# A change to a kernel

A Trainium2 kernel in raw Bass. Each change is traced through the code before it is run; then its result is given, and at the end why.

## The inputs

The reference program's inputs, by name, type and shape:

~~~text
x: float32 [8, 128, 128]
cond_1024: float32 [8, 128]
fside_Bx1x1024x16_0: float32 [8, 1, 128, 16]
L0_cond_router_W: float32 [256, 8]
L0_cond_router_bias: float32 [8]
L0_cond_w1: float32 [128, 256]
L0_cond_w3: float32 [128, 256]
L0_cond_w2: float32 [256, 128]
L0_cond_W1e: float32 [8, 128, 128]
L0_cond_W2e: float32 [8, 128, 128]
L0_ffn_router_w: float32 [8, 128]
L0_ffn_w1: float32 [128, 1536]
L0_ffn_w2: float32 [1536, 128]
L1_cond_W_z: float32 [128, 128]
L1_cond_U_z: float32 [128, 128]
L1_cond_C_z: float32 [128, 128]
L1_cond_b_z: float32 [128]
L1_cond_W_r: float32 [128, 128]
L1_cond_U_r: float32 [128, 128]
L1_cond_C_r: float32 [128, 128]
L1_cond_b_r: float32 [128]
L1_cond_W: float32 [128, 128]
L1_cond_U: float32 [128, 128]
L1_cond_C: float32 [128, 128]
L1_cond_b: float32 [128]
L1_ffn_W1: float32 [8, 128, 512]
L1_ffn_b1: float32 [8, 512]
L1_ffn_W2: float32 [8, 512, 128]
L1_ffn_b2: float32 [8, 128]
L1_ffn_gate_w: float32 [128, 8]
L1_ffn_gate_b: float32 [8]
L1_ffn_temperature: float32 []
L2_cond_W: float32 [128, 128]
L2_cond_fc_bias: float32 [128]
L2_ffn_gate_w: float32 [128, 8]
L2_ffn_gate_b: float32 [8]
L2_ffn_w1: float32 [8, 128, 512]
L2_ffn_b1: float32 [8, 512]
L2_ffn_w2: float32 [8, 512, 128]
L2_ffn_b2: float32 [8, 128]
L3_cond_Wx: float32 [128, 128]
L3_cond_Wh: float32 [128, 128]
L3_cond_b: float32 [128]
L3_ffn_P_w: float32 [64, 128]
L3_ffn_U1: float32 [12, 64]
L3_ffn_U2: float32 [12, 64]
L3_ffn_U3: float32 [12, 64]
L3_ffn_W1: float32 [12, 512, 128]
L3_ffn_W2: float32 [12, 128, 512]
L3_ffn_b2: float32 [12, 128]
~~~

## The kernel

This version passes the check below. Parts that the changes do not touch are left out, as marked.

~~~python
from contextlib import ExitStack
import concourse.bass as bass
from concourse import mybir
F32 = mybir.dt.float32
F32R = mybir.dt.float32r
ALU = mybir.AluOpType
ACT = mybir.ActivationFunctionType
AX = mybir.AxisListType
P = 128
B, T, D = 8, 128, 128
CT = 32
CHUNKS = T // CT
N = CT * B
TILES = N // P
E = 8
E3 = 12
NR3 = 3
F = 512
Q = F // P
R = 16
DA = 64
LU = E * Q // 2
# ... lines 23 to 30 left out
HOLD = 4
MID_SLOT = 7
REST_C = 4
GRU_SLOT = L0_UNITS.index(("F", 5, 0)) + 5
def layer_units(stream, k, first=0, last=LU):
    return [(stream, i, k) for i in range(first, last)]
UNITS = L0_UNITS[:-HOLD] + layer_units("A", 0) + L0_UNITS[-HOLD:]
# ... lines 38 to 41 left out
SLOTS = len(UNITS) + 2
AT = {u: n for n, u in enumerate(UNITS)}
A_START = AT["A", 0, 0]
C3 = AT["A", 0, CHUNKS - 1]
SIG_SLOT = [AT["C", 5, k] + 5 for k in range(CHUNKS)]
SIG_SLOT[2] = AT["C", 5, CHUNKS - 1] + 1
SIG_LATE = SIG_SLOT[1]
GELU_AGAIN = AT["F", 5, 1], A_START - 2
UP_HI_SLOTS = [8, 9] + [14 + e for e in range(E - 2)], [A_START + 4 + 2 * e for e in range(E)]
W1_SLOTS = [AT[stream, i, k] for k in (1, 2) for stream, i in zip("AAABBB", (7, 9, 11, 7, 9, 11))]
def unit(n):
    return UNITS[n] if 0 <= n < len(UNITS) else ("", 0, 0)
def fills_y(u):
    return u[0] in "CF" and u[:2] != ("C", 0) or u[0] in "AB" and u[1] % 2 == 1
DOWNS = [n for n, u in enumerate(UNITS) if fills_y(u)]
def gru_steps(n):
    if n >= A_START:
        return [n - A_START + CT] if n - A_START < (CHUNKS - 1) * CT else []
    return []
def beat(n, quarter):
    g = 4 * (n - GRU_SLOT) + quarter
    if not GRU_SLOT <= n < A_START or g // 3 >= CT or g % 3 == 2:
        return None, None
    return (g // 3, None) if g % 3 == 0 else (None, g // 3)
def rnn_steps(n):
    return [2 * (n - C3), 2 * (n - C3) + 1] if C3 <= n < C3 + CT else []
L3_SCORE, L3_DW, W2_SLOT = [C3 + CT // 2 + i for i in (0, 8, 6)]
POOL_FIRST = [0, 1, 2, 4]
W2_LATE = 6
B2_STEP = 12
L3_WIDE = 8
AHEAD = [C3 + CT - 3 + j for j in range(E3 // 2)]
def x_early(n):
    stream, i, k = unit(n)
    return [("logits0", k)] if (stream, i) == ("A", 0) else [("logits1", k)] if (stream, i) == ("B", 0) else []
def x_mid(n):
    names = [(name, unit(n - lag)[2]) for name, lag, place in (
        ("c", 4, ("C", 5)), ("f", 4, ("F", 5)), ("logits", 5, ("C", 5)), ("sum0", 3, ("A", LU - 1)),
        ("sum1", 3, ("B", LU - 1))) if unit(n - lag)[:2] == place]
    return names
def x_late(n):
    names = [("mid", m) for m in range(3) if n == MID_SLOT + m // 2]
    names += [("zp", unit(n - 3)[2])] if unit(n - 3)[:2] == ("A", LU - 1) else []
    names += [("mid", 3)] if n == MID_SLOT + 4 else []
    names += [("score", 0)] if n == L3_SCORE else []
    return names
X = []
for n in range(SLOTS):
    X += x_early(n) + x_mid(n) + x_late(n)
X += [("sum1", CHUNKS - 1)]
L3_UPS = [(e, q) for e in range(L3_WIDE) for q in range(Q)]
L3_UPS += [(e, 2 * half + h) for half in range(2) for h in range(2) for e in range(L3_WIDE, E3)]
L3_STEPS_FIRST = (1 + L3_UPS.index((E3 - 1, 1))) // 3
M_PRO, M_L3 = 2, 2
Y_L3 = 2 * E3 // 4
def m_of(*name):
    return M_PRO + X.index(name)
U0_L3 = len(UNITS)
Y0_L3 = len(DOWNS)
M0_L3 = M_PRO + len(X)
def routed(l, k):
    return 2 * k + l + 1 + ((l, k) == (1, CHUNKS - 1))
def at(start, n):
    return slice(start, start + n)
def made_by_act(n):
    return sum(stream in "FAB" or stream == "C" and i > 1 for stream, i, c in UNITS[:n + 1])
class OwnOrder:
    def __init__(self, engine, sem):
        self.engine, self.sem, self.n = engine, sem, 0
    def __call__(self, instruction):
        instruction.then_inc(self.sem, 1)
        self.n += 1
        self.engine.wait_ge(self.sem, self.n)
def adaln_ffn_program(nc, a, out):
    with ExitStack() as ctx:
        def sb(name, shape, dtype=F32, scope=ctx):
            return scope.enter_context(nc.sbuf_tensor(name, shape, dtype))
        def parts(name, shape):
            return sb(name + "_hi", shape, F32R), sb(name + "_lo", shape, F32R)
        def psum(name):
            return ctx.enter_context(nc.psum_tensor(name, [P, 512], F32))
        def sem(name):
            return ctx.enter_context(nc.semaphore(name))
        ident = sb("ident", [P, P])
# ... lines 126 to 134 left out
        b2 = [sb(f"l{l}_b2", [P, D], F32R) for l in (1, 2)]
# ... lines 136 to 152 left out
        x3 = sb("x3", [P, T * B])
        x_in = x3[:, :].rearrange("p (b d) -> p b d", b=B)
        x1 = sb("x1", [P, T * B])
# ... lines 156 to 161 left out
        acc_a = sb("acc_a", [P, TILES, D])
        acc_b = sb("acc_b", [P, TILES, D])
# ... lines 164 to 169 left out
        NG = TILES * NR3 * E3
# ... lines 171 to 248 left out
        combT_a = sb("combT_a", [P, N], F32R)
        combT_b = sb("combT_b", [P, N], F32R)
        mix_parts = sb("mix_parts", [P, TILES, 32], F32R)
        pair_w = sb("pair_w", [P, 4 * D], F32R)
        dw1 = nc.dram_tensor("dw1", (CHUNKS, E3, N), F32, kind="Internal").ap()
        U = [psum("U0"), psum("U1")]
        Y = [psum("Y0"), psum("Y1")]
        M = [psum("M0"), psum("M1")]
        ZR = psum("ZR")
        HH = psum("HH")
        ident_made, consts = sem("ident_made"), sem("consts")
        ld_first, ld_l0f = sem("ld_first"), sem("ld_l0f")
        ld_x, ld_small, ld_l0, ld_late = sem("ld_x"), sem("ld_small"), sem("ld_l0"), sem("ld_late")
        ld_w13, ld_bias, third_ready = sem("ld_w13"), sem("ld_bias"), sem("third_ready")
        ld_up, ld_dn = (sem("ld_l1_up"), sem("ld_l2_up")), (sem("ld_l1_dn"), sem("ld_l2_dn"))
        ld_w1, ld_w2 = sem("ld_w1"), [sem(f"ld_w2_{third}") for third in range(E3 // 4)]
        u_full = sem("u_full")
        x_turned, x_first, x_rest = sem("x_turned"), sem("x_first"), sem("x_rest")
        y_full, y_free = sem("y_full"), sem("y_free")
        m_full, m_free = sem("m_full"), sem("m_free")
        e_full, ga_full, gd_full = sem("e_full"), sem("ga_full"), sem("gd_full")
        l3_hid = sem("l3_hid")
        set_up = sem("set_up")
        l0_sig, silu_done = sem("l0_sig"), sem("silu_done")
        gru_zr, gru_gates, gru_rh = sem("gru_zr"), sem("gru_gates"), sem("gru_rh")
        gru_hh, gru_cand, gru_h, gru_keep = sem("gru_hh"), sem("gru_cand"), sem("gru_h"), sem("gru_keep")
        l1_split, z_scaled, pre_full, l2_gelu = sem("l1_split"), sem("z_scaled"), sem("pre_full"), sem("l2_gelu")
        up_hi, up_split = sem("up_hi"), (sem("l1_up_split"), sem("l2_up_split"))
        pair_ready, gru_scaled, b2_ready = sem("pair_ready"), sem("gru_scaled"), sem("b2_ready")
        w1_turned, w1_hi, w1_split, w2_hi = sem("w1_turned"), sem("w1_hi"), sem("w1_split"), sem("w2_hi")
        w2_turned, w2_split = sem("w2_turned"), sem("w2_split")
        zeros, scaled_odd = sem("zeros"), sem("scaled_odd")
        soft_gap, soft_tanh, comb_ready = sem("soft_gap"), sem("soft_tanh"), sem("comb_ready")
        combT_ready = sem("combT_ready")
        dw_stored, dw_loaded, weighted_full = sem("dw_stored"), sem("dw_loaded"), sem("weighted_full")
        scaled_hi, scaled_all = sem("scaled_hi"), sem("scaled_all")
        l3_hid_hi, l3_hid_all = sem("l3_hid_hi"), sem("l3_hid_all")
        relu_done = sem("relu_done")
        rnn_pre, rnn_h = sem("rnn_pre"), sem("rnn_h")
        l3_consts, l3_ready, out_done = sem("l3_consts"), sem("l3_ready"), sem("out_done")
        dve_own, pool_own = sem("dve_own"), sem("pool_own")
        W13_LOADS, L0_LOADS, L0F_LOADS, W1_LOADS, W2_LOADS = 2, 3, 2, 4, 4
        first_loads = [
            (cond[:, :], a["cond_1024"]),
            (rows[:, 0:E], a["L0_cond_router_bias"].unsqueeze(0)),
            (rows[:, E:2 * E], a["L1_ffn_gate_b"].unsqueeze(0)),
            (rows[:, 2 * E:3 * E], a["L2_ffn_gate_b"].unsqueeze(0)),
            (rows[:, 3 * E:], a["L1_ffn_temperature"].unsqueeze(0)),
            (l0_rw[:, :, :], a["L0_cond_router_W"].rearrange("(h d) e -> d h e", h=2)),
            (l0f_rw_in[:, :], a["L0_ffn_router_w"]),
        ]
        small_loads = [
            (gru_c[:, 0:D], a["L1_cond_C_z"]),
            (gru_c[:, D:2 * D], a["L1_cond_C_r"]),
            (gru_c[:, 2 * D:], a["L1_cond_C"]),
            (cond_pair[0:B, :], a["cond_1024"]),
            (cond_pair[32:40, :], a["cond_1024"]),
            (pair_bias[:, 0:D], a["L1_cond_b_z"].unsqueeze(0).to_broadcast([40, D])),
            (pair_bias[:, D:2 * D], a["L1_cond_b_r"].unsqueeze(0).to_broadcast([40, D])),
            (pair_bias[:, 2 * D:3 * D], a["L1_cond_b"].unsqueeze(0).to_broadcast([40, D])),
            (pair_bias[:, 3 * D:], a["L2_cond_fc_bias"].unsqueeze(0).to_broadcast([40, D])),
# ... lines 310 to 329 left out
        def b2_raw(l, part, parts=1):
            return l3_up_turned[:, l, part * D:(part + parts) * D]
# ... lines 332 to 334 left out
        FIRST, SMALL, LATE = len(first_loads), len(small_loads) + len(address_loads), len(late_loads)
        def low_of(j):
            return (scaled_all, POOL_FIRST.index(j) + 1) if j in POOL_FIRST else (scaled_odd, (j - 1) // 2)
        def bank_of(*name):
            return M[m_of(*name) % 2]
        block = ctx.enter_context(nc.Block())
        @block.sync
        def _(sp):
# ... lines 343 to 364 left out
            for dst, src in bias_loads:
                sp.dma_start(dst, src).then_inc(ld_bias, 16)
            sp.wait_ge(u_full, AT["A", LU - 1, CHUNKS - 1] + 1)
            for third in range(E3 // 4):
                for b in range(W2_LOADS):
# ... lines 370 to 372 left out
            def spread_weights(c):
                sp.wait_ge(comb_ready, 2 * CHUNKS + c + (c > 0))
                for b in range(P // 32):
                    sp.dma_start(dw1[c, :, :].rearrange("e (i b t) -> e i b t", i=TILES, t=32)[:, :, b, :],
                                 turned[at(b * 32, E3), :, :]).then_inc(dw_stored, 16)
                sp.wait_ge(dw_stored, 16 * (P // 32) * (c + 1))
                if c:
                    sp.wait_ge(weighted_full, c * (E3 // 2))
                else:
                    sp.wait_ge(u_full, AT["B", 0, CHUNKS - 1] + 1)
                sp.dma_start(l3_bc[:, :, :].rearrange("p e n -> p (e n)"),
                             dw1[c, :, :].rearrange("e n -> (e n)").unsqueeze(0).to_broadcast([P, N * E3])).then_inc(dw_loaded, 16)
            spread_weights(0)
            for c in range(CHUNKS):
                if c < CHUNKS - 1:
                    spread_weights(c + 1)
                for i in range(TILES):
                    sp.wait_ge(y_free, Y0_L3 + c * Y_L3 + (i + 1) * E3 // 4)
                    for b in range(P // CT):
                        sp.dma_start(out[i * (P // CT) + b, c * CT:(c + 1) * CT, :],
                                     acc_a[b * CT:(b + 1) * CT, i, :]).then_inc(out_done, 16)
            sp.wait_ge(out_done, CHUNKS * B * 16)
        @block.gpsimd
        def _(pool):
# ... lines 397 to 427 left out
            for t, n in ((earlier8, E), (earlier12, E3)):
                pool.affine_select(out=t[:, :, :], in_=t[:, :, :], compare_op=ALU.is_gt, fill=0.0,
                                   base=0, pattern=[[1, n], [-1, n]], channel_multiplier=0).then_inc(consts, 1)
            pool.wait_ge(m_free, m_of("mid", 1) + 1)
            pool.wait_ge(zeros, 6)
            own(nc.gpsimd.tensor_tensor(out=pair_bias[:, 3 * D:], in0=pair_bias[:, 3 * D:], in1=cond_pair[:, :], op=ALU.add))
# ... lines 434 to 447 left out
            def gru_keep_of(step):
                h = h_gru[:, at((step - 1) % (2 * CT) * B, B)]
                if step:
                    pool.wait_ge(gru_h, step)
                pool.wait_ge(gru_gates, 2 * step + 2)
                own(nc.gpsimd.tensor_scalar(zh[:, :], zr_s[:, 0, :], -0.5, 0.5, ALU.mult, ALU.add))
                nc.gpsimd.tensor_tensor(out=keep[:, :], in0=zh[:, :], in1=h, op=ALU.mult).then_inc(gru_keep, 1)
            def b2_part(l, part):
                if (l, part) == (0, 0):
                    pool.wait_ge(ld_bias, 16 * len(bias_loads))
                rounded = [b2_raw(l, 2 + side).bitcast(F32R) for side in range(2)]
                if part < 2:
                    own(nc.gpsimd.tensor_copy(rounded[part], b2_raw(l, part)))
                if part == 2:
                    own(nc.gpsimd.tensor_tensor(out=b2_raw(l, 1), in0=b2_raw(l, 1), in1=rounded[1].bitcast(F32), op=ALU.subtract))
                if part == 3:
                    nc.gpsimd.tensor_tensor(out=b2[l][:, :], in0=rounded[0].bitcast(F32), in1=b2_raw(l, 1), op=ALU.add).then_inc(b2_ready, 1)
            for step in range(T):
                gru_keep_of(step)
# ... lines 467 to 471 left out
            def scaled_low(c, j):
                pool.wait_ge(scaled_hi, c * (E3 // 2) + j + 1)
                if c == 0:
                    pool.wait_ge(y_full, DOWNS.index(AT["B", 2 * j + 1, CHUNKS - 1]) + 1)
                source = weighted if c else l3_weighted
                nc.gpsimd.tensor_tensor(out=scaled[1][:, 2 * j:2 * j + 2, :].rearrange("p e n -> p (e n)"),
                                        in0=source[:, j % 2, :],
                                        in1=scaled[0][:, 2 * j:2 * j + 2, :].rearrange("p e n -> p (e n)"),
                                        op=ALU.subtract).then_inc(scaled_all, 1)
            def hidden_low(c, half):
                pool.wait_ge(l3_hid_hi, 2 * c + half + 1)
                nc.gpsimd.tensor_tensor(out=hid3[1][:, half, :], in0=gated[:, half, :], in1=hid3[0][:, half, :],
                                        op=ALU.subtract).then_inc(l3_hid_all, 1)
# ... lines 485 to 494 left out
        def _(sc):
            sc.wait_ge(ident_made, 1)
            nc.scalar.activation(table[:, :], ident[:, 0:1], ACT.Tanh)
            def load_small(loads):
                for dst, src in loads:
                    sc.dma_start(dst, src).then_inc(ld_small, 16)
            sc.wait_ge(zeros, 1)
            load_small(small_loads[:9])
            def sigmoid_c():
                sc.wait_ge(m_free, M_PRO)
                nc.scalar.activation(sig_a[:, 0:T * B // P * E], score[:, 0:T * B // P * E], ACT.Sigmoid).then_inc(l0_sig, 1)
            def mid_copies(n):
                if n == MID_SLOT + 1:
                    m = bank_of("mid", 0)
                    sc.wait_ge(m_full, m_of("mid", 0) + 1)
                    nc.scalar.activation(l2_uT[:, :], m[:, 0:P], ACT.Copy)
                    nc.scalar.activation(l2_wT[:, :], m[:, P:2 * P], ACT.Copy).then_inc(m_free, 1)
                if n == MID_SLOT + 2:
                    m = bank_of("mid", 2)
                    sc.wait_ge(m_full, m_of("mid", 2) + 1)
                    sc.wait_ge(m_free, m_of("mid", 1) + 1)
                    nc.scalar.activation(b1T[:, :], m[:, 0:2 * E * Q], ACT.Copy)
                    nc.scalar.activation(l3_uT[:, :], m[0:DA, 256:256 + NR3 * E3], ACT.Copy).then_inc(m_free, 1)
# ... lines 518 to 521 left out
            def gru_gates_of(step):
                sc.wait_ge(gru_zr, 2 * step + 1)
                nc.scalar.activation(zr_s[:, 1, :], HH[:, at(step % CT * B, B)], ACT.Tanh, scale=0.5).then_inc(gru_gates, 1)
                sc.wait_ge(gru_zr, 2 * step + 2)
                nc.scalar.activation(zr_s[:, 0, :], ZR[:, at(step % CT * B, B)], ACT.Tanh, scale=0.5).then_inc(gru_gates, 1)
            def gru_cand_of(step):
                sc.wait_ge(gru_hh, step + 1)
                nc.scalar.activation(cand[:, :], HH[:, at(N + step % CT * B, B)], ACT.Tanh).then_inc(gru_cand, 1)
            def rnn_step(step):
                sc.wait_ge(rnn_pre, step + 1)
                nc.scalar.activation(h3[:, at((step + 1) * B, B)], ZR[:, at(step % CT * B, B)], ACT.Tanh,
                                     bias=rnn_b[:, 0:1]).then_inc(rnn_h, 1)
# ... lines 534 to 550 left out
            def square_l0(n):
                stream, i, k = unit(n)
                if stream == "F":
                    sc.wait_ge(relu_done, k * 6 + i + 1)
                    nc.scalar.activation(gated[:, n % 4, :], relu[:, i % 2, :], ACT.Square).then_inc(ga_full, 1)
            def sigmoid_l0(n):
                if n in SIG_SLOT:
                    sc.wait_ge(m_free, m_of("logits", SIG_SLOT.index(n)) + 1)
                    nc.scalar.activation(sig_a[:, 0:TILES * E], score[:, 0:TILES * E], ACT.Sigmoid).then_inc(l0_sig, 1)
            def table_of(func):
                nc.scalar.activation(table[:, :], ident[:, 0:1], func)
            def softmax_tanh(count, n, r=R12):
                sc.wait_ge(soft_gap, count)
                nc.scalar.activation(r[1][:, 0:n], r[5][:, 0:n], ACT.Tanh, scale=0.5).then_inc(soft_tanh, 1)
            def routing(n):
                for l, stream in enumerate("AB"):
                    if unit(n - 1)[:2] == (stream, 0):
                        softmax_tanh(routed(l, unit(n - 1)[2]), TILES * E)
                if n == L3_SCORE + 2:
                    softmax_tanh(2 * CHUNKS, TILES * NR3 * E3, R3)
            def l2_input(n):
                if unit(n - 4)[:2] == ("A", LU - 1):
                    k = unit(n - 4)[2]
                    sc.wait_ge(pre_full, k + 1)
                    nc.scalar.activation(l2_in[:, :], bank_of("zp", k)[:, 0:N], ACT.Gelu).then_inc(l2_gelu, 1)
            def up_high(n):
                for l in range(2):
                    if n not in UP_HI_SLOTS[l]:
                        continue
                    e = UP_HI_SLOTS[l].index(n)
                    if e == 0:
                        sc.wait_ge(ld_up[l], 16)
                        if l == 1:
                            sc.wait_ge(y_full, DOWNS.index(AT["C", 5, CHUNKS - 1]) + 1)
                    nc.scalar.activation(up[l][0][:, e, :], (l1_up_raw, l2_up_raw)[l][:, e, :], ACT.Copy).then_inc(up_hi, 1)
            def scaled_first_high(j):
                sc.wait_ge(weighted_full, j + 1)
                sc.wait_ge(u_full, AT["B", 2 * j + 1, CHUNKS - 1] + 1)
                nc.scalar.activation(scaled[0][:, 2 * j:2 * j + 2, :].rearrange("p e n -> p (e n)"), l3_weighted[:, j % 2, :],
                                     ACT.Copy).then_inc(scaled_hi, 1)
            def l3_high(n):
                if n - 1 in AHEAD:
                    scaled_first_high(AHEAD.index(n - 1))
                if n in W1_SLOTS:
                    e = W1_SLOTS.index(n)
                    sc.wait_ge(w1_turned, e + 1)
                    nc.scalar.activation(l3_up[0][:, e, :], l3_up_turned[:, e, :], ACT.Copy).then_inc(w1_hi, 1)
                if 0 <= n - 1 - W2_SLOT < E3:
                    e = n - 1 - W2_SLOT
                    sc.wait_ge(w2_turned, e + 1)
                    nc.scalar.activation(l3_dn[0][:, e, :, :], l3_dn_turned[:, e, :, :], ACT.Copy).then_inc(w2_hi, 1)
# ... lines 602 to 651 left out
            def idle(*_):
                pass
            def scaled_high(c, j):
                sc.wait_ge(weighted_full, c * (E3 // 2) + j + 1)
                nc.scalar.activation(scaled[0][:, 2 * j:2 * j + 2, :].rearrange("p e n -> p (e n)"), weighted[:, j % 2, :],
                                     ACT.Copy).then_inc(scaled_hi, 1)
# ... lines 658 to 681 left out
        def _(dve):
            own = OwnOrder(dve, dve_own)
            v = nc.vector
            def tt(out, in0, in1, op):
                return v.tensor_tensor(out=out, in0=in0, in1=in1, op=op)
            def ts(out, in0, s1, op0, s2=None, op1=None):
                if op1 is None:
                    return v.tensor_scalar(out, in0, s1, None, op0)
                return v.tensor_scalar(out, in0, s1, s2, op0, op1)
            def stt(out, in0, scalar, in1, op0, op1):
                return v.scalar_tensor_tensor(out=out, in0=in0, scalar=scalar, in1=in1, op0=op0, op1=op1)
            def grp(t, g, n):
                return t[:, 0:g * n].rearrange("p (g n) -> p g n", g=g)
            def over(t, g, n):
                return t[:, 0:g].unsqueeze(2).to_broadcast([P, g, n])
            def by_tile(bank):
                return bank[:, 0:TILES * D].rearrange("p (i d) -> p i d", i=TILES)
            def rank_compare(scores, g, n, room, parts=range(3)):
                s = grp(scores, g, n)
                ca, cb = [t[:, 0:g * n * n].rearrange("p (g a b) -> p g a b", g=g, a=n) for t in room]
                other = s.unsqueeze(2).to_broadcast([P, g, n, n])
                mine = s.unsqueeze(3).to_broadcast([P, g, n, n])
                earlier = earlier8 if n == E else earlier12
                if 0 in parts:
                    own(tt(ca, other, mine, ALU.is_gt))
                if 1 in parts:
                    own(tt(cb, other, mine, ALU.is_equal))
                if 2 in parts:
                    own(tt(cb, cb, earlier[:, :, :].unsqueeze(1).to_broadcast([P, g, n, n]), ALU.mult))
            def rank_mask_top(g, n, k, room, r=R12, parts=range(2)):
                score, sig_a, sig_b, rank, mask, gap, top, den = r
                ca, cb = [t[:, 0:g * n * n].rearrange("p (g a b) -> p g a b", g=g, a=n) for t in room]
                if 0 in parts:
                    own(tt(ca, ca, cb, ALU.add))
                if 1 in parts:
                    own(v.tensor_reduce(out=grp(rank, g, n), in_=ca, axis=AX.X, op=ALU.add))
                    own(ts(mask[:, 0:g * n], rank[:, 0:g * n], k - 0.5, ALU.is_lt))
            def top_mask(scores, g, n, k, room):
                rank_compare(scores, g, n, room)
                rank_mask_top(g, n, k, room)
            def softmax_gaps(g, n, r=R12):
                score, sig_a, sig_b, rank, mask, gap, top, den = r
                own(v.tensor_reduce(out=top[:, 0:g], in_=grp(score, g, n), axis=AX.X, op=ALU.max))
                tt(grp(gap, g, n), grp(score, g, n), over(top, g, n), ALU.subtract).then_inc(soft_gap, 1)
            def softmax_terms(count, g, n, r=R12):
                m = g * n
                score, sig_a, sig_b, rank, mask, gap, top, den = r
                dve.wait_ge(soft_tanh, count)
                own(ts(sig_b[:, 0:m], sig_a[:, 0:m], -1.0, ALU.mult, 1.0, ALU.add))
                own(v.reciprocal(sig_b[:, 0:m], sig_b[:, 0:m]))
                own(stt(sig_a[:, 0:m], sig_a[:, 0:m], 1.0, sig_b[:, 0:m], ALU.add, ALU.mult))
# ... lines 733 to 745 left out
            def h_of(step):
                return h_gru[:, at(step % (2 * CT) * B, B)]
            def gru_reset(step):
                h = h_of(step - 1)
                dve.wait_ge(gru_gates, 2 * step + 1)
                if step:
                    dve.wait_ge(gru_h, step)
                stt(rh[:, :], zr_s[:, 1, :], 1.0, h, ALU.add, ALU.mult).then_inc(gru_rh, 1)
            def gru_update(step):
                dve.wait_ge(gru_cand, step + 1)
                dve.wait_ge(gru_keep, step + 1)
                own(stt(fresh[:, :], zr_s[:, 0, :], 1.0, cand[:, :], ALU.add, ALU.mult))
                stt(h_of(step), fresh[:, :], 0.5, keep[:, :], ALU.mult, ALU.add).then_inc(gru_h, 1)
            def split_l1(step):
                if step % CT not in (CT // 2 + 4, CT - 1):
                    return
                half = step % CT == CT - 1
                if half:
                    dve.wait_ge(gru_h, step + 1)
                src = h_gru[:, at(step // CT % 2 * N + half * (N // 2), N // 2)]
                cols = at(half * (N // 2), N // 2)
                own(v.tensor_copy(l1_x[0][:, cols], src))
                tt(l1_x[1][:, cols], src, l1_x[0][:, cols], ALU.subtract).then_inc(l1_split, 1)
            def x_part(i, steps):
                return v.tensor_copy(xT.rearrange("d (t b) -> d b t", b=B)[:, at(4 * i, 4), steps],
                                     Y[i][:, :].rearrange("d (b t) -> d b t", b=4)[:, :, steps])
# ... lines 772 to 774 left out
            for i in range(2):
                x_part(i, at(CT, T - CT)).then_inc(x_rest, 1)
            dve.wait_ge(m_full, 1)
            own(v.tensor_copy(condT[:, :], M[0][:, 0:B]))
            v.tensor_copy(cond_tok[:, :].rearrange("d (t b) -> d t b", b=B),
# ... lines 780 to 785 left out
            GX = T * B // P
            SX = GX * E
            def scores_c():
                dve.wait_ge(m_full, M_PRO)
                own(v.tensor_copy(okay[:, :], M[1][:, SX:SX + E]))
                tt(grp(score, GX, E), grp(M[1], GX, E), okay[:, :].unsqueeze(1).to_broadcast([P, GX, E]), ALU.add).then_inc(m_free, 1)
            def route_c(tiles, parts):
                g = len(tiles)
# ... lines 794 to 814 left out
                if 5 in parts:
                    own(ts(okay_c, okay_c, -0.5, ALU.mult, 0.5, ALU.add))
                    own(tt(grp(mask_c, g, E), grp(mask_c, g, E), over(okay_c, g, E), ALU.mult))
                    own(tt(comb_c, comb_c, mask_c, ALU.add))
            def add_expert(j, pieces, part, acc, comb, first=False):
                if part == 0:
                    dve.wait_ge(y_full, j + 1)
# ... lines 822 to 833 left out
            S = TILES * E
            def f_router_compare(k):
                dve.wait_ge(l0_sig, k + 1)
                rank_compare(sig_a, TILES, E, (cmp_a, cmp_b))
            def f_router_weights(k, parts=range(3)):
                comb_b = comb_f[k % 2]
                if 0 in parts:
                    own(tt(comb_b[:, :], sig_a[:, 0:S], mask[:, 0:S], ALU.mult))
                    own(v.tensor_reduce(out=den[:, 0:TILES], in_=grp(comb_b, TILES, E), axis=AX.X, op=ALU.add))
                if 1 in parts:
                    own(ts(den[:, 0:TILES], den[:, 0:TILES], 1e-20, ALU.add))
                    own(v.reciprocal(den[:, 0:TILES], den[:, 0:TILES]))
                if 2 in parts:
                    own(tt(grp(comb_b, TILES, E), grp(comb_b, TILES, E), over(den, TILES, E), ALU.mult))
            PAIR = [((i * 2 + e2) * D, e2, i) for e2 in range(2) for i in range(TILES)]
            def finish(n):
                stream, i, k = unit(n)
                if (stream, i) == ("C", 0):
                    dve.wait_ge(e_full, k + 1)
                    stt(silu[:, :], act[:, :], 1.0, U[n % 2][:, :], ALU.add, ALU.mult).then_inc(silu_done, 1)
                if (stream, i) == ("C", 1):
                    dve.wait_ge(u_full, n + 1)
                    dve.wait_ge(silu_done, k + 1)
                    stt(gated[:, n % 4, :], silu[:, :], 0.5, U[n % 2][:, :], ALU.mult, ALU.mult).then_inc(gd_full, 1)
            def add_l0(n, part):
# ... lines 859 to 862 left out
                if (stream, i) == ("C", 1):
                    if part == 0:
                        dve.wait_ge(y_full, j + 1)
                        v.tensor_copy(acc_a[:, :, :], by_tile(Y[j % 2])).then_inc(y_free, 1)
                        dve.wait_ge(y_free, j + 1)
                elif stream == "C":
# ... lines 869 to 872 left out
                elif part < TILES:
                    add_expert(j, [(t * D, t, t, 2 + i) for t in range(TILES)], part, acc_b, comb_f[k % 2])
            def taken(*name):
                dve.wait_ge(m_full, m_of(*name) + 1)
                return bank_of(*name)
            def later_set_up():
                m = taken("mid", 1)
                dve.wait_ge(m_free, m_of("mid", 0) + 1)
                tt(pair_bias[:, 0:3 * D], pair_bias[:, 0:3 * D], m[0:40, 0:3 * D], ALU.add).then_inc(m_free, 1)
            def take_sums(n):
                if n == MID_SLOT + 1:
                    later_set_up()
                stream, i, k = unit(n - 4)
                if (stream, i, k) == ("C", 5, 0):
                    dve.wait_ge(m_free, m_of("mid", 2) + 1)
                if (stream, i, k) == ("C", 5, 1):
                    dve.wait_ge(m_free, m_of("mid", 3) + 1)
                if (stream, i) == ("C", 5):
                    ts(c0[k % 2][:, :], taken("c", k)[:, 0:N], 1.0 / 3.0, ALU.mult).then_inc(m_free, 1)
                if (stream, i) == ("F", 5):
                    tt(x1[:, at(k * N, N)], xT[:, at(k * N, N)], taken("f", k)[:, 0:N], ALU.add).then_inc(m_free, 1)
                stream, i, k = unit(n - 5)
                if (stream, i) == ("C", 5):
                    v.tensor_copy(score[:, 0:S], taken("logits", k)[:, 0:S]).then_inc(m_free, 1)
            def up_low(n):
                if n - 1 in UP_HI_SLOTS[1]:
                    e = UP_HI_SLOTS[1].index(n - 1)
                    dve.wait_ge(up_hi, E + e + 1)
                    tt(l2_up_lo[:, e, :], l2_up_raw[:, e, :], l2_up_hi[:, e, :], ALU.subtract).then_inc(up_split[1], 1)
            def turn_w1(n):
                if n in W1_SLOTS:
                    e = W1_SLOTS.index(n)
                    if e == 0:
                        dve.wait_ge(ld_w1, 16 * W1_LOADS)
                        dve.wait_ge(b2_ready, 2)
                    v.transpose(l3_up_turned[:, e, :].rearrange("p (q b f) -> p b q f", q=Q, f=32),
                                stage[:, at(e * F, F)].rearrange("p (b q f) -> p b q f", q=Q, f=32)).then_inc(w1_turned, 1)
                if n - 2 in W1_SLOTS:
                    e = W1_SLOTS.index(n - 2)
                    dve.wait_ge(w1_hi, e + 1)
                    tt(l3_up[1][:, e, :], l3_up_turned[:, e, :], l3_up[0][:, e, :], ALU.subtract).then_inc(w1_split, 1)
            def w2_low(e):
                dve.wait_ge(w2_hi, e + 1)
                tt(l3_dn[1][:, e, :, :], l3_dn_turned[:, e, :, :], l3_dn[0][:, e, :, :], ALU.subtract).then_inc(w2_split, 1)
            def turn_w2(n):
                e = n - W2_SLOT
                if 0 <= e < E3:
                    if e % 4 == 0:
                        dve.wait_ge(ld_w2[e // 4], 16 * W2_LOADS)
                    v.transpose(l3_dn_turned[:, e, :, :].rearrange("p q (j o) -> p j q o", o=32),
                                w2_raw[:, e, :, :, :]).then_inc(w2_turned, 1)
                if 0 <= e - 3 < W2_LATE:
                    w2_low(e - 3)
            def route_f_quarter(n, quarter):
                for k, slot in enumerate(SIG_SLOT):
                    place = 4 * (n - slot - 1) + quarter - 1
                    if place == 0:
                        dve.wait_ge(l0_sig, k + 2)
                    if place in (0, 1, 2):
                        rank_compare(sig_a, TILES, E, (cmp_a, cmp_b), (place,))
                    if place in (3, 4):
                        rank_mask_top(TILES, E, 2, (cmp_a, cmp_b), parts=(place - 3,))
                    if place in (5, 6, 7):
                        f_router_weights(k, (place - 5,))
            def add_layer(n):
                stream, i, k = unit(n)
                if stream and stream in "AB" and i % 2 == 1:
                    j, e = DOWNS.index(n), i // 2
                    acc, comb_l = ((acc_a, mix_l[0]), (acc_b, mix_l[1]))[stream == "B"]
                    if e == 0:
                        dve.wait_ge(comb_ready, routed(int(stream == "B"), k))
                    for part in range(TILES):
                        add_expert(j, [(t * D, t, t, e) for t in range(TILES)], part, acc, comb_l, e == 0)
            def routing_scores(l, k):
                bank = taken(f"logits{l}", k)
                tt(grp(score, TILES, E), grp(bank, TILES, E),
                   bc[:, (1 + l) * E:(2 + l) * E].unsqueeze(1).to_broadcast([P, TILES, E]), ALU.add).then_inc(m_free, 1)
                dve.wait_ge(m_free, m_of(f"logits{l}", k) + 1)
                if l == 0:
                    own(ts(score[:, 0:S], score[:, 0:S], inv_temp[:, 0:1], ALU.mult))
                softmax_gaps(TILES, E)
            def layer_sums(n):
                stream, i, k = unit(n - 3)
                if (stream, i) == ("A", LU - 1):
                    x = x1[:, at(k * N, N)]
                    tt(x, x, taken("sum0", k)[:, 0:N], ALU.add).then_inc(m_free, 1)
                    tt(z1m[:, :].rearrange("p (t b) -> p t b", b=B), taken("zp", k)[:, N:].rearrange("p (t b) -> p t b", b=B),
                       rank_mask[:, 0:B].unsqueeze(1).to_broadcast([P, CT, B]), ALU.mult).then_inc(z_scaled, 1)
                if (stream, i) == ("B", LU - 1):
                    tt(x3[:, at(k * N, N)], x1[:, at(k * N, N)], taken("sum1", k)[:, 0:N], ALU.add).then_inc(m_free, 1)
                stream, i, k = unit(n - 4)
                if (stream, i) == ("A", LU - 1):
                    dve.wait_ge(l2_gelu, k + 1)
                    own(v.tensor_copy(l2_x[0][:, :], l2_in[:, :]))
                    tt(l2_x[1][:, :], l2_in[:, :], l2_x[0][:, :], ALU.subtract).then_inc(m_free, 1)
            def split_weights(l, k):
                dve.wait_ge(comb_ready, routed(l, k))
                mix = mix_l[l][:, :, 0:E]
                parts = mix_parts[:, :, :].rearrange("p i (s e) -> p i s e", e=E)
                if (l, k) == (0, 0):
                    dve.wait_ge(zeros, 5)
                own(v.tensor_copy(parts[:, :, 0:3:2, :], mix.unsqueeze(2).to_broadcast([P, TILES, 2, E])))
                own(tt(parts[:, :, 1, :], mix, parts[:, :, 0, :], ALU.subtract))
            def turn_weights(weights, turned, on_groups):
                own(v.transpose(turned[:, :, :].rearrange("p i t -> p (i t)"), weights.rearrange("p i t -> p (i t)")))
                return tt(on_groups[:, :].rearrange("p (i b t) -> p i b t", i=TILES, t=32),
                          turned[:, :, :].unsqueeze(2).to_broadcast([P, TILES, P // 32, 32]),
                          group_mask[:, :].unsqueeze(1).unsqueeze(3).to_broadcast([P, TILES, P // 32, 32]), ALU.mult)
            def routing(n):
                for l, stream in enumerate("AB"):
                    for back in (0, 1, 2, 3, 4, 5):
                        if unit(n - back)[:2] != (stream, 0):
                            continue
                        k = unit(n - back)[2]
                        if back == 0:
                            routing_scores(l, k)
                        if back == 1:
# ... lines 990 to 996 left out
                        if back == 5:
                            split_weights(l, k)
                            turn_weights(mix_parts[:, :, :].bitcast(F32), comb_turned, (combT_a, combT_b)[l]).then_inc(combT_ready, 1)
            def l3_gather(c):
                dve.wait_ge(rnn_h, (c + 1) * CT)
                v.tensor_copy(l3_in.rearrange("p (b t) -> p b t", b=B),
                              h3[:, at(c * N + B, N)].rearrange("p (t b) -> p b t", b=B)).then_inc(l3_ready, 1)
            def l3_residual(c):
                v.tensor_copy(x3_c.rearrange("p (b t) -> p b t", b=B),
                              x3[:, at(c * N, N)].rearrange("p (t b) -> p b t", b=B)).then_inc(l3_ready, 1)
            GR = TILES * NR3
            def l3_scores(idx, bank):
                dve.wait_ge(m_full, idx + 1)
                v.tensor_copy(R3[0][:, :], bank[:, 0:GR * E3]).then_inc(m_free, 1)
                dve.wait_ge(m_free, idx + 1)
                softmax_gaps(GR, E3, R3)
            def l3_compare(parts=range(3)):
                rank_compare(R3[0], GR, E3, (l3_cmp_a, l3_cmp_b), parts)
            def l3_mask(parts=range(2)):
                rank_mask_top(GR, E3, 3, (l3_cmp_a, l3_cmp_b), R3, parts)
            def l3_weights(c):
                dve.wait_ge(comb_ready, 2 * CHUNKS + c + (c > 0))
                turn_weights(third[:, :, :], third_turned, dwT_third).then_inc(third_ready, 1)
            def taken_late(n):
                if n == L3_SCORE:
                    l3_scores(m_of("score", 0), bank_of("score", 0))
                if n == L3_DW:
                    l3_weights(0)
            def bc_of(j):
                return l3_bc[:, 2 * j:2 * j + 2, :]
            def l3_scale_first(j):
                if j == 0:
                    dve.wait_ge(dw_loaded, 16)
                if j >= 2:
                    dve.wait_ge(*low_of(j - 2))
                tt(l3_weighted[:, j % 2, :].rearrange("p (e n) -> p e n", e=2), bc_of(j),
                   l3_in.unsqueeze(1).to_broadcast([P, 2, N]), ALU.mult).then_inc(weighted_full, 1)
            def l3_low_first(j):
                dve.wait_ge(scaled_hi, j + 1)
                dve.wait_ge(y_full, DOWNS.index(AT["B", 2 * j + 1, CHUNKS - 1]) + 1)
                tt(scaled[1][:, 2 * j:2 * j + 2, :].rearrange("p e n -> p (e n)"), l3_weighted[:, j % 2, :],
                   scaled[0][:, 2 * j:2 * j + 2, :].rearrange("p e n -> p (e n)"), ALU.subtract).then_inc(scaled_odd, 1)
# ... lines 1039 to 1051 left out
            def l3_ahead(n):
                if n - 3 in AHEAD and AHEAD.index(n - 3) not in POOL_FIRST:
                    l3_low_first(AHEAD.index(n - 3))
                if n - 1 in AHEAD:
                    l3_scale_first(AHEAD.index(n - 1))
# ... lines 1057 to 1107 left out
            def l3_scale(c, j):
                done = c * (E3 // 2) + j
                if j == 0:
                    dve.wait_ge(dw_loaded, 16 * (c + 1))
                dve.wait_ge(scaled_all, done - 1 - E3 // 2 + len(POOL_FIRST))
                tt(weighted[:, j % 2, :].rearrange("p (e n) -> p e n", e=2), bc_of(j),
                   l3_in.unsqueeze(1).to_broadcast([P, 2, N]), ALU.mult).then_inc(weighted_full, 1)
# ... lines 1115 to 1118 left out
            def l3(c, route_next):
# ... lines 1120 to 1130 left out
                sums = m0 + 1 if route_next else m0
                dve.wait_ge(m_full, sums + 1)
                if c:
                    dve.wait_ge(out_done, c * (B * 16))
                v.tensor_copy(acc_a[:, :, :], by_tile(M[0])).then_inc(m_free, 1)
                dve.wait_ge(m_free, sums + 1)
                if route_next:
# ... lines 1138 to 1160 left out
        def _(pe):
            def mm(out, lhsT, rhs, start=True, stop=True, shared=False):
                return nc.tensor.matmul(out, lhsT, rhs, start=start, stop=stop, skip_group_check=shared)
            def mm3(out, lhsT, rhs, first, last, shared=False):
                mm(out, lhsT[0], rhs[0], first, False, shared)
                mm(out, lhsT[1], rhs[0], False, False, shared)
                return mm(out, lhsT[0], rhs[1], False, last, shared)
            def tiles(t):
                return [t[:, i * P:(i + 1) * P] for i in range(TILES)]
            def wait_m(idx):
                pe.wait_ge(m_free, idx - 1)
            def transpose_tiles(bank, acc):
                for i in range(TILES):
                    last = nc.tensor.transpose(bank[:, i * P:(i + 1) * P], acc[:, i, :], ident[:, :])
                last.then_inc(m_full, 1)
            def keep_busy(products):
                for _ in range(products):
                    mm(HH[:, 0:P], ident[:, :], ident[:, :])
# ... lines 1179 to 1186 left out
            def router_c():
# ... lines 1188 to 1190 left out
                mm(M[0][:, B:B + 3 * E + 1], ones_row[:, 0:P], rows[:, :])
                mm(M[0][:, 64:64 + E], l0f_rw_in[:, :], ident[0:E, 0:E]).then_inc(m_full, 1)
                pe.wait_ge(x_rest, 2)
                rows_again = [l0_rw[:, half, :].unsqueeze(1).to_broadcast([P, P // E, E]) for half in range(2)]
# ... lines 1195 to 1197 left out
                last = mm(M[1][:, at(T * B // P * E, P)], cond_tok[:, :], rows_again[1])
                last.then_inc(m_full, 1)
            def bank(*name):
                wait_m(m_of(*name))
                return bank_of(*name)
            def later_set_up():
                pe.wait_ge(ld_small, 16 * SMALL)
                m = bank("mid", 0)
                nc.tensor.transpose(m[:, 0:P], l2_v[:, :], ident[:, :])
                nc.tensor.transpose(m[:, P:2 * P], l2_w_in[:, :], ident[:, :]).then_inc(m_full, 1)
                m = bank("mid", 1)
                pe.wait_ge(set_up, 2)
                mm(m[0:40, 0:3 * D], cond_tok[:, 0:40], gru_c[:, :]).then_inc(m_full, 1)
            def address_set_up():
                m = bank("mid", 2)
                mm(m[:, 0:2 * E * Q], b1_in[:, :], ident[0:2 * E * Q, 0:2 * E * Q])
                mm(m[0:DA, 256:256 + NR3 * E3], l3_u_in[:, :], ident[0:NR3 * E3, 0:NR3 * E3]).then_inc(m_full, 1)
            def score_set_up():
                pe.wait_ge(m_free, m_of("mid", 2) + 1)
                m = bank("mid", 3)
                mm(m[:, 0:NR3 * E3], l3_p_in[:, :], l3_uT[:, :]).then_inc(m_full, 1)
            def gru_inputs(chunk):
                for g, bank in ((0, ZR[:, 0:N]), (1, HH[:, 0:N]), (2, HH[:, N:2 * N])):
                    mm(bank, pair_w[:, g * D:(g + 1) * D], sel_pair[:, :], g != 2, False, True)
                    mm(bank, gru_w[:, g, :], x1[:, at(chunk * N, N)], False, False, True)
            def gru_gates_of(step):
# ... lines 1224 to 1229 left out
                if step % CT == 0:
                    pe.wait_ge(m_free, m_of("f", step // CT) + 1)
                    gru_inputs(step // CT)
                h = h_gru[:, at((step - 1) % (2 * CT) * B, B)]
                for g in (1, 0):
                    mm((ZR, HH)[g][:, at(step % CT * B, B)], gru_u[:, g, :], h, False, False, True).then_inc(gru_zr, 1)
            def gru_cand_of(step):
                pe.wait_ge(gru_rh, step + 1)
                mm(HH[:, at(N + step % CT * B, B)], gru_u[:, 2, :], rh[:, :], False, False, True).then_inc(gru_hh, 1)
            def rnn_inputs(c):
                if c:
                    pe.wait_ge(rnn_h, c * CT)
                mm(ZR[:, 0:N], rnn_w[:, 0, :], x3[:, at(c * N, N)], True, False, True)
            def rnn_step(step):
                if step:
                    pe.wait_ge(rnn_h, step)
                mm(ZR[:, at(step % CT * B, B)], rnn_w[:, 1, :], h3[:, at(step * B, B)], False, False, True).then_inc(rnn_pre, 1)
            def wait_hidden(n):
                stream, i, k = unit(n)
                if (stream, i) == ("C", 0):
                    pe.wait_ge(silu_done, k + 1)
                elif (stream, i) == ("C", 1):
                    pe.wait_ge(gd_full, k + 1)
                else:
                    pe.wait_ge(ga_full, made_by_act(n))
# ... lines 1255 to 1273 left out
            def project_waits(n):
# ... lines 1275 to 1282 left out
                if (stream, i) == ("F", 0):
                    pe.wait_ge(m_free, m_of("c", k) + 1)
                if (stream, i) == ("A", 0):
                    pe.wait_ge(l1_split, 2 * (k + 1))
                if (stream, i) == ("B", 0):
                    pe.wait_ge(m_free, m_of("zp", k) + 1)
                if stream in "AB" and k == 0 and i % 2 == 0:
                    pe.wait_ge(up_split[stream == "B"], i // 2 + 1)
# ... lines 1291 to 1306 left out
            def down(n, halves=(0, 1)):
# ... lines 1308 to 1332 left out
                if 1 in halves:
                    last.then_inc(y_full, 1)
            def logits(n):
                stream, i, k = unit(n)
                if not stream or stream not in "AB" or i:
# ... lines 1338 to 1340 left out
                    m, x = bank("logits0", k), h_gru[:, at(k % 2 * N, N)]
                else:
                    pe.wait_ge(m_free, m_of("zp", k) + 1)
                    m, x = bank("logits1", k), l2_in
                for t, xt in enumerate(tiles(x)):
                    last = mm(m[:, t * E:(t + 1) * E], xt, gate_w[:, int(stream == "B"), :])
                last.then_inc(m_full, 1)
            def sums_l0(n):
                stream, i, k = unit(n - 4)
                if (stream, i) == ("C", 5):
                    pe.wait_ge(y_free, DOWNS.index(n - 4) + 1)
                    transpose_tiles(bank("c", k), acc_a)
                if (stream, i) == ("F", 5):
                    pe.wait_ge(y_free, DOWNS.index(n - 4) + 1)
                    transpose_tiles(bank("f", k), acc_b)
                stream, i, k = unit(n - 5)
                if (stream, i) == ("C", 5):
                    pe.wait_ge(m_free, m_of("c", k) + 1)
                    m = bank("logits", k)
                    for t, x in enumerate(tiles(c0[k % 2])):
                        last = mm(m[:, t * E:(t + 1) * E], x, l0f_rw[:, :])
                    last.then_inc(m_full, 1)
            def layer_sum(n):
                stream, i, k = unit(n - 3)
                if not stream or stream not in "AB" or i != LU - 1:
                    return
                l = int(stream == "B")
                m = bank(f"sum{l}", k)
                pe.wait_ge(combT_ready, 2 * k + l + 1)
                if k == 0:
                    pe.wait_ge(b2_ready, l + 1)
                if (l, k) == (0, 0):
                    pe.wait_ge(ld_bias, 16 * len(bias_loads))
                mm(m[:, 0:N], b2[l][:, :], (combT_a, combT_b)[l][:, :], True, False, True)
                pe.wait_ge(y_free, DOWNS.index(n - 3) + 1)
                for t in range(TILES):
                    last = mm(m[:, t * P:(t + 1) * P], (acc_a, acc_b)[l][:, t, :], ident[:, :], False, True, True)
                last.then_inc(m_full, 1)
            def l2_pre(n):
                if unit(n - 4)[:2] == ("A", LU - 1):
                    k = unit(n - 4)[2]
                    pe.wait_ge(z_scaled, k + 1)
                    mm(bank_of("zp", k)[:, 0:N], l2_uT[:, :], z1m[:, :], False, True, True).then_inc(pre_full, 1)
            def l2_inner(n):
                if unit(n - 3)[:2] == ("A", LU - 1):
                    k = unit(n - 3)[2]
                    m, x = bank("zp", k), x1[:, at(k * N, N)]
                    mm(m[:, 0:N], pair_w[:, 3 * D:], sel_pair[:, :], True, False, True)
                    pe.wait_ge(m_free, m_of("sum0", k) + 1)
                    mm(m[:, 0:N], l2_wT[:, :], x, False, False, True)
                    mm(m[:, N:], l2_v[:, :], x, False, True, True).then_inc(m_full, 1)
            def idle(*_):
                pass
            def l3_scores(c, idx, bank):
                pe.wait_ge(l3_ready, 2 * c + 1)
                wait_m(idx)
                for i in range(TILES):
                    last = mm(bank[:, i * NR3 * E3:(i + 1) * NR3 * E3], l3_in[:, i * P:(i + 1) * P], l3_sT[:, :])
                last.then_inc(m_full, 1)
            def l3_first(n):
                if n == L3_SCORE:
                    l3_scores(0, m_of("score", 0), bank_of("score", 0))
            for n in range(A_START):
                for quarter in range(4):
                    gates, cand_step = beat(n, quarter)
# ... lines 1406 to 1444 left out
            def l3(c, step, route_next):
# ... lines 1446 to 1463 left out
                for i in range(TILES):
                    mm(M[0][:, i * D:(i + 1) * D], dwT_third[:, i * P:(i + 1) * P], l3_b2[:, :], True, False)
                    last = mm(M[0][:, i * D:(i + 1) * D], x3_c[:, i * P:(i + 1) * P], ident[:, :], False, True)
                last.then_inc(m_full, 1)
                n = 0
                for i in range(TILES):
# ... lines 1470 to 1494 left out
_INS = ["x", "cond_1024", "fside_Bx1x1024x16_0", "L0_cond_router_W", "L0_cond_router_bias", "L0_cond_w1", "L0_cond_w3",
# ... lines 1496 to 1501 left out
def kernel(**inputs):
# ... lines 1503 to 1507 left out
    for name in _INS:
        arr = np.atleast_1d(np.ascontiguousarray(inputs[name]))
        arrays[name + "_dram"] = arr
        aps[name] = nc.dram_tensor(name + "_dram", arr.shape, F32, kind="ExternalInput").ap()
    out = nc.dram_tensor("out_dram", (B, T, D), F32, kind="ExternalOutput").ap()
# ... lines 1513 to 1516 left out
~~~

## The check

Each version is built for the chip and then run in the instruction-level simulator with its race detector on. The run must end, and the outputs must be finite and agree with the reference within bounds. A version can fail by a data race, a semaphore race, a deadlock, NaN or inf, wrong values, a read of memory that it has not written, or a refusal by the build. The simulator fills memory that was never written with NaN and refuses most reads of bytes that still belong to an earlier tile.

## Change 1, to the kernel above

~~~diff
--- before.py
+++ after.py
@@ -76,8 +76,8 @@
     return [("logits0", k)] if (stream, i) == ("A", 0) else [("logits1", k)] if (stream, i) == ("B", 0) else []
 def x_mid(n):
     names = [(name, unit(n - lag)[2]) for name, lag, place in (
-        ("c", 4, ("C", 5)), ("f", 4, ("F", 5)), ("logits", 5, ("C", 5)), ("sum0", 3, ("A", LU - 1)),
-        ("sum1", 3, ("B", LU - 1))) if unit(n - lag)[:2] == place]
+        ("c", 4, ("C", 5)), ("f", 4, ("F", 5)), ("logits", 5, ("C", 5)), ("bias0", 3, ("A", LU - 1)),
+        ("sum0", 3, ("A", LU - 1)), ("bias1", 3, ("B", LU - 1)), ("sum1", 3, ("B", LU - 1))) if unit(n - lag)[:2] == place]
     return names
 def x_late(n):
     names = [("mid", m) for m in range(3) if n == MID_SLOT + m // 2]
@@ -88,7 +88,7 @@
 X = []
 for n in range(SLOTS):
     X += x_early(n) + x_mid(n) + x_late(n)
-X += [("sum1", CHUNKS - 1)]
+X += [("bias1", CHUNKS - 1), ("sum1", CHUNKS - 1)]
 L3_UPS = [(e, q) for e in range(L3_WIDE) for q in range(Q)]
 L3_UPS += [(e, 2 * half + h) for half in range(2) for h in range(2) for e in range(L3_WIDE, E3)]
 L3_STEPS_FIRST = (1 + L3_UPS.index((E3 - 1, 1))) // 3
@@ -955,11 +955,16 @@
                 stream, i, k = unit(n - 3)
                 if (stream, i) == ("A", LU - 1):
                     x = x1[:, at(k * N, N)]
+                    tt(x, x, taken("bias0", k)[:, 0:N], ALU.add).then_inc(m_free, 1)
+                    dve.wait_ge(m_free, m_of("bias0", k) + 1)
                     tt(x, x, taken("sum0", k)[:, 0:N], ALU.add).then_inc(m_free, 1)
                     tt(z1m[:, :].rearrange("p (t b) -> p t b", b=B), taken("zp", k)[:, N:].rearrange("p (t b) -> p t b", b=B),
                        rank_mask[:, 0:B].unsqueeze(1).to_broadcast([P, CT, B]), ALU.mult).then_inc(z_scaled, 1)
                 if (stream, i) == ("B", LU - 1):
-                    tt(x3[:, at(k * N, N)], x1[:, at(k * N, N)], taken("sum1", k)[:, 0:N], ALU.add).then_inc(m_free, 1)
+                    x = x3[:, at(k * N, N)]
+                    tt(x, x1[:, at(k * N, N)], taken("bias1", k)[:, 0:N], ALU.add).then_inc(m_free, 1)
+                    dve.wait_ge(m_free, m_of("bias1", k) + 1)
+                    tt(x, x, taken("sum1", k)[:, 0:N], ALU.add).then_inc(m_free, 1)
                 stream, i, k = unit(n - 4)
                 if (stream, i) == ("A", LU - 1):
                     dve.wait_ge(l2_gelu, k + 1)
@@ -1365,17 +1370,16 @@
                 if not stream or stream not in "AB" or i != LU - 1:
                     return
                 l = int(stream == "B")
-                m = bank(f"sum{l}", k)
+                m = bank(f"bias{l}", k)
                 pe.wait_ge(combT_ready, 2 * k + l + 1)
                 if k == 0:
                     pe.wait_ge(b2_ready, l + 1)
                 if (l, k) == (0, 0):
                     pe.wait_ge(ld_bias, 16 * len(bias_loads))
-                mm(m[:, 0:N], b2[l][:, :], (combT_a, combT_b)[l][:, :], True, False, True)
+                mm(m[:, 0:N], b2[l][:, :], (combT_a, combT_b)[l][:, :]).then_inc(m_full, 1)
+                m = bank(f"sum{l}", k)
                 pe.wait_ge(y_free, DOWNS.index(n - 3) + 1)
-                for t in range(TILES):
-                    last = mm(m[:, t * P:(t + 1) * P], (acc_a, acc_b)[l][:, t, :], ident[:, :], False, True, True)
-                last.then_inc(m_full, 1)
+                transpose_tiles(m, (acc_a, acc_b)[l])
             def l2_pre(n):
                 if unit(n - 4)[:2] == ("A", LU - 1):
                     k = unit(n - 4)[2]
~~~

### Trace

1. Hunks, in order.
 - `x_mid`: adds `("bias0", 3, ("A", LU - 1))` before `sum0` and `("bias1", 3, ("B", LU - 1))` before `sum1`. Touches `X`, every later `m_of`, and the bank parity of `M`.
 - Tail of `X`: `("bias1", 3)` precedes `("sum1", 3)`.
 - DVE `layer_sums`, A: x1 is updated twice, with a wait on `m_free` between. B: x3 is written from x1 plus bias, then updated in place.
 - PE `layer_sum`: the bias product goes alone into bank `bias{l}` with its own `m_full`. The accumulators go into bank `sum{l}` through `transpose_tiles`.

2. Count of uses. CHUNKS is 4. `unit(n - 3)` reaches the A end of all four chunks inside `range(SLOTS)`, giving 4 `bias0`. SLOTS is len(UNITS)+2, so n - 3 reaches at most len(UNITS)-2. The last unit is not covered by the loop, so its pair comes from the tail line. If that unit is B 11 of chunk 3, as the tail's name says, `bias1` also totals 4. `len(X)` grows by 8, an even number, so `M0_L3 = M_PRO + len(X)` keeps its parity. This matters because l3 names `M[0]` literally: `by_tile(M[0])` and `mm(M[0][:, i * D:...`. Parity closes it.

3. Does PE issue order match `X`? Let A 11 sit at slot p and its bias have index s. At slot p+3 `X` holds bias s, sum s+1, then zp s+2 from `x_late`. PE takes `bank("bias0")`, then `bank("sum0")` in `layer_sum`, and `l2_inner` takes zp. DVE reads bias, sum, then zp. The slot loop that places these calls is partly left out, but the new uses sit inside one function in both engines, so they add no ordering question beyond the existing sum/zp pair.

4. Bank reuse. `wait_m(idx)` is `pe.wait_ge(m_free, idx - 1)`.
 - bias s needs m_free >= s-1, so uses up to s-2 are released.
 - sum s+1 needs >= s, so use s-1 is released. It lies in the bank opposite bias, so the transposes can run while DVE reads bias without touching its bank.
 - zp s+2 needs >= s+1, which is the release of bias, its own bank's last user. `pe.wait_ge(m_free, m_of("sum0", k) + 1)` then precedes the products that read x1.
 The Trainium skill's PSUM page says two engines on one bank and quadrant raise a collision. Each write here follows the previous reader's release.

5. Deadlock question: sum now requires use s-1 to be released before PE proceeds. Can DVE release s-1 only after `layer_sums`? At slot p+3, `c` and `f` need unit p-1 to be C 5 or F 5, but it is A 10 or B 10. `logits` needs unit p-2, which is A 9 or B 9. So no `x_mid` neighbour precedes bias in that slot. The remaining candidate is an early `logits0`/`logits1` at p+3 itself, if unit p+3 has index 0. For chunk 0 of A, UNITS places the four held L0 units at p+1 to p+4, so p+3 is an L0 unit. The later order is in the lines left out (38 to 41). If 12-unit streams follow each other, unit p+3 has index 2 and the last logits was at p+1, released by `routing_scores` in that slot. A zp predecessor is released at its own slot plus one. Even the old zp waited for m_free >= s before `l2_inner` went on. No printed line shows a cycle.

6. First trip, A chunk 0. PE waits for `combT_ready` 1, `b2_ready` 1 and `ld_bias`, runs the bias product, and m_full becomes s+1. DVE's `taken("bias0", 0)` passes, adds, and m_free becomes s+1. PE independently waits for `y_free`, from additions DVE makes for the unit at p, then transposes, and m_full becomes s+2. DVE then adds sum. PE's transposes need nothing from the first DVE add, so the two cannot wait on each other.
 Middle trip, B chunk 1: same pair without zp. The next use waits on the bias release, made in the same `layer_sums`.
 Last trip, B chunk 3: its bias has index M0_L3-2 and its sum M0_L3-1. The sum waits for m_free >= M0_L3-2, meaning everything before bias is released. The next use, M0_L3, needs the bias release. The l3 waits are partly left out, but printed ones count from indices.

7. Same-engine read after write on DVE. The Trainium skill's Vector page warns that the DRAIN does not make a read after write safe. The first `tt(x, ...)` increments `m_free`, and `dve.wait_ge(m_free, m_of("bias0", k) + 1)` stands before the second reads x. Can another increment satisfy it? Reaching s+1 needs a release of index s or later. The sum's only release is the following DVE instruction, and zp's is later still. Indices below s supply only s increments, so the bias increment is required. The B branch has the same line, so x3 is covered.

8. x1 is now modified before sum is full. Could PE still be reading that chunk? `gru_inputs(k)` was issued before the A stream of chunk k could obtain `h_gru`, and the skill's tensor page says matmuls complete in program order, so the bias `m_full` follows them. `l2_inner` waits for the sum release, so it sees both additions. B only reads x1. x3's earlier role as `x_in` ended at the initial transposes that feed `xT`, far upstream.

9. `combT_a`/`combT_b` reuse: `turn_weights` overwrites them for the next chunk. The bias `m_full` covers that matmul's read, and DVE takes it in `layer_sums`, before the later rewrite. The accumulators are covered as before by the sum's `m_full`, placed on the last transpose.

10. Legality and bits. The bias product has F32R on both sides, the same operands as before, with start and stop true, writing 256 fp32 columns. `transpose_tiles` takes fp32 `acc[:, i, :]` and fp32 `ident`, two 128-column outputs in one bank, with nothing accumulated afterwards. The skill's PSUM page says clearing bits leaves data intact, so the second transpose does not spoil the first. zp begins with start True and its columns N: follow in the cleared bank. Each DVE add has only one PSUM input.

11. Values. Formerly x + (bias + acc), now (x + bias) + acc: the same three terms once each, differing by fp32 rounding. `acc` transposed equals the former product with `ident`. A near tie in later routing could amplify that rounding, but it stays a small risk.

12. Weighing: no certain fault appears. The riskiest access is the second DVE add reading x1 or x3 just written. It is closed by `dve.wait_ge(m_free, m_of("bias0", k) + 1)` and its `bias1` twin. Remaining doubt lies in the hidden unit order and l3 index arithmetic. The forecast is a pass.

Verdict before the run: it passes the check (chance of passing: 88 in 100).

### Result

The version passed the check. It also gave the right result on a Trainium2 chip.

## Why change 1 passed

A near version failed with a data race:

~~~text
PsumBankConflict: PSUM bank conflict (core 0): DVE READ(M0) and the earlier PE WRITE(M0) both use PSUM bank 4, partitions 0-31, and nothing orders them: the earlier instruction is PE instruction #642 and engine DVE is only synchronized with PE instructions through #640.
Prior Instruction I-6500 :  PE Matmult out=[dt.float32@M0_set+128:[[512, 128], [1, 128]]] in=[dt.float32@ident_set:[[128, 128], [1, 128]], dt.float32@acc_a_set+128:[[256, 128], [1, 128]]] start_tensor_calc=True stop_tensor_calc=True is_transpose=True tile_size=(128, 128) tile_position=(0, 0)  update:S[m_full]++1
[cut]
~~~

From that version to this one (the hunks that bear on the fault; 3 others are left out):

~~~diff
--- before.py
+++ after.py
@@ -77,6 +77,6 @@
 def x_mid(n):
     names = [(name, unit(n - lag)[2]) for name, lag, place in (
-        ("c", 4, ("C", 5)), ("f", 4, ("F", 5)), ("logits", 5, ("C", 5)), ("sum0", 3, ("A", LU - 1)),
-        ("sum1", 3, ("B", LU - 1))) if unit(n - lag)[:2] == place]
+        ("c", 4, ("C", 5)), ("f", 4, ("F", 5)), ("logits", 5, ("C", 5)), ("bias0", 3, ("A", LU - 1)),
+        ("sum0", 3, ("A", LU - 1)), ("bias1", 3, ("B", LU - 1)), ("sum1", 3, ("B", LU - 1))) if unit(n - lag)[:2] == place]
     return names
 def x_late(n):
@@ -956,6 +956,6 @@
                 if (stream, i) == ("A", LU - 1):
                     x = x1[:, at(k * N, N)]
-                    dve.wait_ge(bias_full, 2 * k + 1)
-                    own(tt(x, x, bank_of("sum0", k)[:, N:], ALU.add))
+                    tt(x, x, taken("bias0", k)[:, 0:N], ALU.add).then_inc(m_free, 1)
+                    dve.wait_ge(m_free, m_of("bias0", k) + 1)
                     tt(x, x, taken("sum0", k)[:, 0:N], ALU.add).then_inc(m_free, 1)
                     tt(z1m[:, :].rearrange("p (t b) -> p t b", b=B), taken("zp", k)[:, N:].rearrange("p (t b) -> p t b", b=B),
@@ -1371,5 +1371,5 @@
                     return
                 l = int(stream == "B")
-                m = bank(f"sum{l}", k)
+                m = bank(f"bias{l}", k)
                 pe.wait_ge(combT_ready, 2 * k + l + 1)
                 if k == 0:
@@ -1377,5 +1377,6 @@
                 if (l, k) == (0, 0):
                     pe.wait_ge(ld_bias, 16 * len(bias_loads))
-                mm(m[:, N:], b2[l][:, :], (combT_a, combT_b)[l][:, :]).then_inc(bias_full, 1)
+                mm(m[:, 0:N], b2[l][:, :], (combT_a, combT_b)[l][:, :]).then_inc(m_full, 1)
+                m = bank(f"sum{l}", k)
                 pe.wait_ge(y_free, DOWNS.index(n - 3) + 1)
                 transpose_tiles(m, (acc_a, acc_b)[l])
~~~

The easiest place to break is the DVE add of the bias while PE transposes the accumulators. Here `m = bank(f"sum{l}", k)` takes a second index right after `bias{l}`. Because `bank_of` is `M[m_of(*name) % 2]`, the transposes land in the other bank. The bias bank is next written only after `wait_m` sees the bias add's `m_free`.

The near version put the bias in columns `N:` of the `sum` bank, signalled `bias_full`, and went straight on to `transpose_tiles(m, ...)` in that same bank. DVE's `dve.wait_ge(bias_full, 2 * k + 1)` orders it after the bias product only. The message fits: the PE write is the transpose of `acc_a`'s second tile into `M0_set+128`, the one that carries `m_full`. It is #642, while DVE is synchronized through #640, likely the bias product. The message does not print the DVE instruction; it is likely the add from `bank_of("sum0", k)[:, N:]`.

Disjoint columns do not help. The rule is in the message and in the Trainium skill's PSUM page: two engines may not touch one bank and quadrant unordered. The second add's read of `x` is held by the `m_free` wait on bias.

The trace in hindsight. The forecast was right. Step 4 decided it: "It lies in the bank opposite bias", plus zp waiting for the bias release.

False, all from one wrong count: step 2 "B 11 of chunk 3", step 3 "Let A 11 sit at slot p", step 5 "it is A 10 or B 10", "A 9 or B 9" and "12-unit streams". `LU = E * Q // 2` is 8 * 4 // 2 = 16, so the last unit is 15, and the two before it are 14 and 13. The conclusions stand, since none of these is C 5 or F 5, and unit p+3 still does not have index 0.

Steps 2, 3, 5 and 6 rested partly on left-out unit order, slot loop or l3 waits. The result settles the doubts about order, deadlock and rounding for this check.

To carry over. When a PSUM result is split so that one engine reads the first part while PE still writes the second, check that the parts lie in different banks or quadrants, or that the read and PE's writes are ordered, as when the read waits for the last write; separate columns of one bank are not enough.
